# A change to a kernel

A Trainium2 kernel in raw Bass. Each change is traced through the code before it is run; then its result is given, and at the end why.

## The inputs

From the reference program:

~~~python
kernel_name = 'mk_xattn_ffn_d1_seqx_r4_51124d'
_drawn_inputs = setup_inputs
def setup_inputs(seed: int=0):
    np.random.seed(seed)
    _w = jnp.asarray
    def _rec_inputs():
        import jax
        import jax.numpy as jnp
        _rk = jax.random.key(seed)
        x = 7.22e-05 + 1 * jax.random.normal(jax.random.fold_in(_rk, 1), (2, 1024, 256), jnp.float32)
        _lenS = 1024 - jax.random.randint(jax.random.fold_in(_rk, 7), (2,), 0, max(1, 1024 // 4) + 1, jnp.int32)
        _lenS2 = 77 - jax.random.randint(jax.random.fold_in(_rk, 8), (2,), 0, max(1, 77 // 4) + 1, jnp.int32)
        _ctx_1024P = jax.random.normal(jax.random.fold_in(_rk, 11), (2, 16, 256), jnp.float32)
        _ctx_1024c = jax.random.dirichlet(jax.random.fold_in(_rk, 511), 0.3 * jnp.ones((16,), jnp.float32), (2, 77))
        _ctx_1024t = jnp.einsum('bsk,bkd->bsd', _ctx_1024c, _ctx_1024P)
        _ctx_1024t = _ctx_1024t * jax.lax.rsqrt(jnp.mean(jnp.square(_ctx_1024t)) + 1e-12) * 0.953939
        ctx_1024 = 4.13588e-05 + 0.999923 * (_ctx_1024t + 0.3 * jax.random.normal(jax.random.fold_in(_rk, 611), (2, 77, 256), jnp.float32))
        return (x, ctx_1024)
    x, ctx_1024 = _rec_inputs()
    def _L0_xattn_setup():
        import jax, jax.numpy as jnp
        import numpy as np
        N_HEAD = 16
        key = jax.random.key(seed)
        ks = jax.random.split(key, 5)
        b, l, d = (4, 512, 256)
        dh = d // N_HEAD
        return {'q': jax.random.normal(ks[0], (b, l, d), dtype=jnp.float32), 'kv': jax.random.normal(ks[1], (b, l, d), dtype=jnp.float32), 'Wq': jax.random.normal(ks[2], (d, d), dtype=jnp.float32) * 0.02, 'Wkv': jax.random.normal(ks[3], (2 * dh, d), dtype=jnp.float32) * 0.02, 'Wc': jax.random.normal(ks[4], (d, d), dtype=jnp.float32) * 0.02}
    _L0_xattn_all = _L0_xattn_setup()
    _L0_xattn_in = {k: v for k, v in _L0_xattn_all.items() if k in ('Wq', 'Wkv', 'Wc')}
    del _L0_xattn_all
    def _L0_ffn_setup():
        import jax, jax.numpy as jnp
        import numpy as np
        HIDDEN = 256
        INTER = 512
        NUM_EXPERTS = 8
        TOPK = 2
        STD = 0.02
        key = jax.random.key(seed)
        k1, k2, k3, k4 = jax.random.split(key, 4)
        return {'hidden_states': jax.random.normal(k1, (1, 512, HIDDEN), dtype=jnp.float32), 'w1': jax.random.normal(k2, (NUM_EXPERTS, 2 * INTER, HIDDEN), dtype=jnp.float32) * STD, 'w2': jax.random.normal(k3, (NUM_EXPERTS, HIDDEN, INTER), dtype=jnp.float32) * STD, 'router_w': jax.random.normal(k4, (NUM_EXPERTS, HIDDEN), dtype=jnp.float32) * STD}
    _L0_ffn_all = _L0_ffn_setup()
    _L0_ffn_in = {k: v for k, v in _L0_ffn_all.items() if k in ('w1', 'w2', 'router_w')}
    del _L0_ffn_all
    return {'x': x, 'ctx_1024': ctx_1024, 'L0_xattn_Wq': _L0_xattn_in['Wq'], 'L0_xattn_Wkv': _L0_xattn_in['Wkv'], 'L0_xattn_Wc': _L0_xattn_in['Wc'], 'L0_ffn_w1': _L0_ffn_in['w1'], 'L0_ffn_w2': _L0_ffn_in['w2'], 'L0_ffn_router_w': _L0_ffn_in['router_w']}
def setup_inputs(seed=0):
    import zlib
    import numpy as np
    out = dict(_drawn_inputs(seed))
    spreads = {}
    factors = {'L0_xattn_Wq': 8.0, 'L0_ffn_w1': 8.0, 'L0_ffn_w2': 8.0, 'L0_ffn_router_w': 8.0}
    for name, (base, spread) in spreads.items():
        noise = np.random.default_rng([zlib.crc32(name.encode()), seed]).standard_normal(out[name].shape)
        drawn = base * np.exp(spread * noise) if base else spread * noise
        out[name] = jnp.asarray(drawn.astype(out[name].dtype))
    for name, factor in factors.items():
        out[name] = (out[name] * factor).astype(out[name].dtype)
    return out
~~~

## The kernel

This version passes the check below. Parts that the changes do not touch are left out, as marked.

~~~python
from contextlib import ExitStack
import concourse.bass as bass
from concourse import mybir
F32 = mybir.dt.float32
F32R = mybir.dt.float32r
F16 = mybir.dt.float16
BF16 = mybir.dt.bfloat16
I32 = mybir.dt.int32
U32 = mybir.dt.uint32
ALU = mybir.AluOpType
ACT = mybir.ActivationFunctionType
AX = mybir.AxisListType
ds = bass.ds
P = 128
D = 256
DC = D // P
B = 2
S = 1024
T = B * S // P
HT = 4
QW = HT * P
NH = T // HT
NK = 77
H = 16
DH = D // H
SX = NK + 8
RW = D + 8
E = 8
FI = 512
FC = FI // P
BLK = 2 * S * B // P + E - 1
GR = 4
LAST = (BLK - 1) // GR
# ... lines 34 to 40 left out
EPS = 1e-5
assert DH ** -0.5 == SCALE and NC % LR == 0 and T * E == P
# ... lines 43 to 53 stand in the diff
def build(nc, x, ctxT, Wq, WqT, WkvT, Wc, WcT, routerT, w, out):
    rows = nc.dram_tensor("rows", [(T + 1) * P, RW], F32).ap()
    lows = nc.dram_tensor("lows", [NC, P, CW], BF16).ap()
    with ExitStack() as ctx:
        def sb(name, shape, dt=F32):
            return ctx.enter_context(nc.sbuf_tensor(name, shape, dt))
        def sem(name):
            return ctx.enter_context(nc.semaphore(name))
        ps = ctx.enter_context(nc.psum_tensor("ps", [P, 8, 512], F32))
# ... lines 63 to 65 left out
        iota_i = sb("iota_i", [P, H], I32)
        row_i = sb("row_i", [P, H], I32)
        blk_f = sb("blk_f", [P, BLK])
        tok_f = sb("tok_f", [P, T])
        spare = sb("spare", [P, 1])
        k128 = sb("k128", [P, T])
        desc = sb("desc", [P, NK])
# ... lines 73 to 75 left out
        ident = sb("ident", [P, P])
        tri = sb("tri", [P, P], BF16)
        ones = sb("ones", [P, P], BF16)
        sel = sb("sel", [P, H], F32R)
        slot4 = sb("slot4", [P, HT])
        X = sb("X", [P, T, D])
        WQT = sb("WQT", [P, DC, D])
# ... lines 83 to 86 left out
        kT = sb("kT", [P, B, NK])
        vv = sb("vv", [NK, B, DH])
        kb = sb("kb", [P, B, 2, HT, NK], F32R)
        vc = sb("vc", [NK, B, 32])
        cc = sb("cc", [NK, B])
        f0 = sb("f0", [P, 1])
        k0 = sb("k0", [P, 1])
        st = sb("st", [P, T, 6])
        mv = sb("mv", [P, T, 2])
        ve = sb("ve", [P, T])
        rs = sb("rs", [P, T])
        sd = sb("sd", [P, T])
        ng = sb("ng", [P, T])
        nm = sb("nm", [P, T])
        xn = sb("xn", [P, HT, D])
        m8 = sb("m8", [P, HT, 8])
        i8 = sb("i8", [P, HT, 8], U32)
# ... lines 104 to 110 stand in the diff
        rden = sb("rden", [P, HT, 4])
        oT = sb("oT", [P, HT, DC, P])
        g2 = sb("g2", [P, HT, E])
# ... lines 114 to 119 stand in the diff
        j8 = sb("j8", [P, HT, 8], U32)
        ef = sb("ef", [P, 2, HT])
        o12 = sb("o12", [P, 2, HT, E])
        pr = sb("pr", [P, 2, HT, E])
        cnt = sb("cnt", [P, HT, E], BF16)
        csum = sb("csum", [P, E])
        runs = sb("runs", [P, NH + 1, E], BF16)
# ... lines 127 to 135 left out
        tab = sb("tab", [P, P], F16)
        nb = sb("nb", [P, E])
        end = sb("end", [P, E])
        pickb = sb("pickb", [P, BLK], F16)
        eb = sb("eb", [P, BLK], I32)
        idx = sb("idx", [P, BLK], U32)
# ... lines 142 to 147 left out
        W1lo = sb("W1lo", [P, E * WC1, CW], BF16)
        qh, ql = qhl[:, :, 0], qhl[:, :, 1]
# ... lines 150 to 156 stand in the diff
        oh1 = oh[:].rearrange("p t n -> p (t n)")
        bval = oh1[:, 0:2 * HT * P].bitcast(F16).rearrange("p (n q) -> p n q", q=P)
        xyb = oh1[:, 0:D + FI]
        asel = WQT[:].rearrange("p c d -> p (c d)").bitcast(F16).rearrange("p (n q) -> p n q", q=P)
        ebc, ebn = (pT1[:, n * BLK * E:(n + 1) * BLK * E].rearrange("p (b e) -> p b e", e=E) for n in range(2))
        ebf, first, colb, tokp, idf = (pT1[:, 2 * BLK * E + n * BLK:2 * BLK * E + (n + 1) * BLK] for n in range(5))
        ce = pT1[:, 2 * BLK * E + 5 * BLK:2 * BLK * E + 5 * BLK + E * T].rearrange("p (e t) -> p e t", t=T)
# ... lines 164 to 166 left out
        CT = pT1[:, DC * D:DC * (D + B * NK)].rearrange("p (c n) -> p c n", c=DC)
        xg = xr
        x_hi, x_lo = kb1[:, 0:D], kb1[:, D:2 * D]
        y_hi, y_lo = mT[:], kb1[:, 2 * D:2 * D + FI]
        x_b = xyb[:, 0:D]
        y_b = xyb[:, D:D + FI]
        W2lo = X[:].rearrange("p t d -> p (t d)").bitcast(BF16).rearrange("p (n w) -> p n w", w=CW)
# ... lines 174 to 188 left out
        consts = sem("consts")
# ... lines 190 to 215 left out
        cnt_mm = sem("cnt_mm")
        mask = sem("mask")
# ... lines 218 to 224 stand in the diff
        ex_ok = sem("ex_ok")
        pv_mm = sem("pv_mm")
# ... lines 227 to 233 left out
        x2_ok = sem("x2_ok")
        g2_ok = sem("g2_ok")
        st2_ok = sem("st2_ok")
# ... lines 237 to 242 stand in the diff
        exr_ok = sem("exr_ok")
        rows_ok = sem("rows_ok")
        rows_out = sem("rows_out")
# ... lines 246 to 251 left out
        sl_ok = sem("sl_ok")
        hot_ok = sem("hot_ok")
        tab_mm = sem("tab_mm")
        tab_ok = sem("tab_ok")
        tot_mm = sem("tot_mm")
        rt_l = sem("rt_l")
        pickb_ok = sem("pickb_ok")
        idx_mm = sem("idx_mm")
# ... lines 260 to 278 left out
        def _(sp):
            for u in range(NH):
                sp.dma_start(X[:, u * HT:(u + 1) * HT, :], x[u * QW:(u + 1) * QW, :].rearrange("(t p) d -> p t d", p=P)
                             ).then_inc(x_in[u], 16)
                if u == 1:
                    sp.dma_start(WCN[:, :, 0:D], Wc.rearrange("(c p) n -> p c n", p=P)).then_inc(wc_in, 16)
                    sp.dma_start(WQT[:], WqT.rearrange("(c p) n -> p c n", p=P)).then_inc(wqt_in, 16)
            sp.dma_start(WC[:, :, 0:D], WcT.rearrange("(c p) n -> p c n", p=P)).then_inc(wc_in, 16)
            for e in range(E):
                sp.dma_start(raw[:, 2 + e * EC:2 + (e + 1) * EC, :], w[e * EC:(e + 1) * EC].rearrange("n p w -> p n w")
                             ).then_inc(raw_in[e], 16)
            sp.wait_ge(pad_ok, 1)
            sp.dma_start(rows[T * P:(T + 1) * P, :], xr[:, 0, :]).then_inc(rows_out, 16)
            sp.dma_start(out[T * P:(T + 1) * P, :], xr[:, 0, 0:D]).then_inc(rows_out, 16)
            def keep_lows(start, stop):
                for n in range(start, stop):
                    sp.wait_ge(low_ok, n + 1)
                    sp.dma_start(lows[n], low[:, n % LR, :]).then_inc(low_out[n % LR], 16)
            def keep_residual(v):
                sp.wait_ge(x2_ok, (v + 1) * HT)
                sp.dma_start(out[v * QW:(v + 1) * QW, :].rearrange("(t p) d -> p t d", p=P),
# ... lines 300 to 305 stand in the diff
                for j in range(LR):
                    sp.wait_ge(low_out[j], 16 * ((e + 1) * EC // LR))
            def inner_lows(v):
                sp.wait_ge(l2_mm, (v + 1) * STEPS)
                for e in range(2 * v, 2 * v + 2):
                    stored(e)
                    sp.dma_start(W1lo[:, e * WC1:(e + 1) * WC1, :],
                                 lows[e * EC:e * EC + WC1].rearrange("n p w -> p n w")).then_inc(low_in, 16)
            def outer_lows(v):
                sp.wait_ge(x2_out, 16 * (v + 1))
                sp.wait_ge(xn2_ok, (v + 1) * HT)
                for e in range(2 * v, 2 * v + 2):
                    stored(e)
                    sp.dma_start(W2lo[:, e * WC2:(e + 1) * WC2, :],
                                 lows[e * EC + WC1:(e + 1) * EC].rearrange("n p w -> p n w")).then_inc(low_in, 16)
            kept = 0
            for v in range(NH - 1):
                at = high_before(v + 1, SLOTS - 1)
# ... lines 324 to 330 stand in the diff
            keep_lows(kept, NC)
            inner_lows(NH - 1)
# ... lines 333 to 336 left out
        def _(pool):
            def iota(t, pattern, mult=0, start=0):
                pool.iota(t, pattern=pattern, base=start, channel_multiplier=mult,
# ... lines 340 to 342 left out
            iota(iota_i[:], [[0, H]], 1)
            iota(iota_h[:], [[1, P]])
            pool.memset(half[:], -0.5).then_inc(iotas, 1)
            iota(blk_f[:], [[1, BLK]])
            iota(tok_f[:], [[P, T]], 1, 1)
            iota(k128[:], [[P, T]])
            iota(desc[:], [[-1, NK]], 0, NK)
            iota(cum[:], [[1, E], [-1, E]])
            iota(spare[:], [[0, 1]], 1, T * P + 1)
            pool.wait_ge(iotas, 11)
            for u in range(NH):
# ... lines 354 to 357 left out
                pool.tensor_tensor(nm[:, here], ng[:, here], rs[:, here], ALU.mult).then_inc(nm_ok, 1)
            def splits(start, stop):
                for n in range(start, stop):
# ... lines 361 to 363 left out
                    pool.tensor_tensor(low[:, n % LR, :], raw[:, n + 2, :], W[:, n, :].bitcast(F32), ALU.subtract
                                       ).then_inc(low_ok, 1)
            done = 0
            for v in range(NH):
                until = high_before(v + 1, SLOTS - 1)
                splits(done, until)
# ... lines 370 to 375 stand in the diff
            pool.wait_ge(x2_out, 16 * NH)
            def at_rows(b):
                return bass.IndirectOffsetOnAxis(ap=idx[:, b:b + 1], axis=0)
            for b in range(BLK + GR):
                if b >= GR:
# ... lines 381 to 384 left out
                    pool.indirect_dma_start(out=out, out_offset=at_rows(c), in_=ob[:, c % GR, :], in_offset=None,
                                            compute_op=ALU.add).then_inc(sc_out, 16)
                if b < BLK:
                    pool.indirect_dma_start(out=xg[:, b % GR, :], out_offset=None, in_=rows, in_offset=at_rows(b)
                                            ).then_inc(g_in[b % GR], 16)
            pool.wait_ge(sc_out, 16 * BLK)
        @block.scalar
        def _(act):
# ... lines 393 to 396 left out
            def x_normal(u):
                act.wait_ge(nm_ok, u + 1)
                for i in range(HT):
# ... lines 400 to 402 left out
                    act.activation(xn[:, i, :], X[:, q, :], ACT.Identity, bias=nm[:, q:q + 1], scale=rs[:, q:q + 1]
# ... lines 404 to 406 left out
            act.copy(GT[:, :, :, 0:NK], ps[:, 0, 0:2 * B * NK].rearrange("p (c b n) -> p c b n", c=DC, b=B)
# ... lines 408 to 411 left out
            act.copy(vv[:], ps[0:NK, 1, 160:160 + B * DH].rearrange("p (b n) -> p b n", b=B)).then_inc(kv_out, 1)
# ... lines 413 to 431 left out
            def maxima_turned(u):
                act.wait_ge(mx_tr, u + 1)
                act.copy(mT[:], ps[:, 5, :]).then_inc(mT_ok, 1)
            def exps(u, s):
# ... lines 436 to 439 left out
                act.activation(pT[0:NK, 4 * (n % 2):4 * (n % 2) + 4, :], ps[0:NK, 0:4, :], ACT.Exp).then_inc(ex_ok, 1)
# ... lines 441 to 470 left out
            high(HIGH_HEAD[2])
            turns(3)
# ... lines 473 to 493 stand in the diff
                act.wait_ge(xh_ok, b + 1)
                act.copy(x_b, x_hi.bitcast(F32)).then_inc(xb_ok, 1)
            def result(b, j, first):
# ... lines 497 to 500 left out
                act.activation(ob[:, j, :], ps[:, 4, 0:D], ACT.Copy, scale=xg[:, j, ds(e + D, 1)]).then_inc(ob_ok, 1)
            def step(i, first, last):
                for j in range(GR if not last else BLK - i * GR):
# ... lines 504 to 506 left out
                    if not (last and b == BLK - 1):
# ... lines 508 to 518 left out
            result(BLK - 1, (BLK - 1) % GR, False)
        @block.vector
        def _(dve):
            dve.wait_ge(iotas, 5)
            dve.tensor_scalar(ident[:], iota_f[:], iota_p[:, 0:1], None, ALU.is_equal).then_inc(consts, 1)
            dve.memset(ones_f, 1.0).then_inc(consts, 1)
            dve.memset(ones[:], 1.0).then_inc(consts, 1)
            dve.tensor_scalar(tri[:], iota_f[:], iota_p[:, 0:1], None, ALU.is_gt).then_inc(consts, 1)
            dve.tensor_scalar(row_i[:], iota_i[:], 31, None, ALU.bitwise_and).then_inc(consts, 1)
            dve.tensor_scalar(iota_i[:], iota_i[:], 4, 3, ALU.logical_shift_right, ALU.bitwise_and).then_inc(consts, 1)
            dve.wait_ge(consts, 6)
            dve.tensor_tensor(sel[:], row_i[:], iota_f[:, 0:H], ALU.is_equal).then_inc(consts, 1)
            dve.tensor_tensor(slot4[:], iota_i[:, 0:HT], iota_f[:, 0:HT], ALU.is_equal).then_inc(consts, 1)
            def moments(u):
                here = slice(u * HT, (u + 1) * HT)
                dve.wait_ge(x_in[u], 16)
                for t in range(u * HT, (u + 1) * HT):
                    dve.bn_stats(st[:, t, :], X[:, t, :]).then_inc(ln_st, 1)
# ... lines 537 to 540 left out
                dve.tensor_scalar(ng[:, here], mv[:, here, 0], -1.0, None, ALU.mult).then_inc(ln_v, 1)
                dve.tensor_scalar(ve[:, here], mv[:, here, 1], EPS, None, ALU.add).then_inc(ln_v, 1)
            def picks(u):
# ... lines 544 to 546 left out
                dve.tensor_tensor(sd[:, here], ve[:, here], rs[:, here], ALU.mult).then_inc(sd_ok, 1)
                dve.wait_ge(sc_mm, u + 1)
                for i in range(HT):
                    dve.max(m8[:, i, :], sc[:, i, 0:NK]).then_inc(pick, 1)
                for i in range(HT):
                    dve.wait_ge(pick, 9 * u + i + 1)
                    dve.max_index(i8[:, i, :], m8[:, i, :], sc[:, i, 0:NK]).then_inc(pick, 1)
                dve.wait_ge(sd_ok, u + 1)
                dve.wait_ge(pick, 9 * u + 8)
                dve.tensor_tensor(x0[:, here, :], sc[:, :, NK:SX], sd[:, here].unsqueeze(2).broadcast_to([P, HT, E]),
                                  ALU.mult).then_inc(sc_used, 1)
                dve.tensor_copy(i8f[:], i8[:, :, 0]).then_inc(pick, 1)
                dve.wait_ge(pick, 9 * u + 9)
                for i in range(HT):
                    dve.tensor_scalar(oh[:, u * HT + i, :], iota_h[:, 0:NK], i8f[:, i:i + 1], None, ALU.is_equal
                                      ).then_inc(oh_ok, 1)
            def q_low(u, j):
                dve.wait_ge(qh_ok, 2 * u + j + 1)
                dve.tensor_tensor(ql[:, u, j, :], ps[:, 4 + j, :], qh[:, u, j, :].bitcast(F32), ALU.subtract
# ... lines 566 to 571 left out
            def picked(b):
                dve.wait_ge(cnt_mm, b + 1)
                dve.tensor_copy(cc[:, b:b + 1], ps[0:NK, COUNTS[b], 400:401]).then_inc(kb_ok, 1)
                chain(dve.tensor_scalar(pk, ps[:, COUNTS[b], 320:320 + NK], 0.5, None, ALU.is_ge))
                chain(dve.tensor_tensor(k1, pk, desc[:], ALU.mult))
                chain(dve.tensor_reduce(f0[:], k1, AX.X, ALU.max))
            def replaced(b):
                dve.wait_ge(kv_out, 2)
                chain(dve.scalar_tensor_tensor(k1, k1, f0[:, 0:1], kT[:, b, :], ALU.is_equal, ALU.mult))
                chain(dve.tensor_reduce(k0[:], k1, AX.X, ALU.add))
                chain(dve.tensor_scalar(un, pk, -1.0, 1.0, ALU.mult, ALU.add))
                chain(dve.tensor_tensor(k1, pk, kT[:, b, :], ALU.mult))
                chain(dve.scalar_tensor_tensor(kp, un, k0[:, 0:1], k1, ALU.mult, ALU.add))
            def spread(b):
                dve.tensor_tensor(kb[:, b, 0], kp.unsqueeze(1).broadcast_to([P, HT, NK]),
                                  slot4[:].unsqueeze(2).broadcast_to([P, HT, NK]), ALU.mult).then_inc(kb_ok, 1)
                dve.tensor_scalar(vc[:, b, 0:DH], vv[:, b, :], cc[:, b:b + 1], None, ALU.mult).then_inc(kb_ok, 1)
                dve.tensor_copy(vc[:, b, DH:DH + 1], cc[:, b:b + 1]).then_inc(kb_ok, 1)
                dve.wait_ge(kb_ok, KB * b + 2)
                for h in range(HT):
                    dve.scalar_tensor_tensor(kb[:, b, 1, h, :], kp, slot4[:, h:h + 1], kb[:, b, 0, h, :].bitcast(F32),
                                             ALU.mult, ALU.subtract).then_inc(kb_ok, 1)
# ... lines 594 to 608 stand in the diff
                dve.wait_ge(tu_mm, n + 1)
                if u and s == 0:
# ... lines 611 to 614 left out
                dve.tensor_tensor(on[:].rearrange("p t (j r o w) -> p t j r o w", j=2, r=4, o=2)[:, :, j, :, o, :],
                                  uv[:, :, :, 0:DH], rden[:].unsqueeze(3).broadcast_to([P, HT, 4, DH]), ALU.mult
                                  ).then_inc(on_ok, 1)
# ... lines 618 to 623 stand in the diff
                dve.bn_stats(st2[:, i, :], X[:, q, :]).then_inc(st2_ok, 1)
                dve.wait_ge(g2_ok, q + 1)
                dve.max(v8[:, i, :], g2[:, i, :]).then_inc(top, 1)
                dve.wait_ge(st2_ok, q + 1)
                dve.bn_aggr(mv2[:, i, :], st2[:, i, :]).then_inc(mv2_ok, 1)
                dve.wait_ge(top, TOPS * v + 2 * i + 1)
                dve.max_index(j8[:, i, :], v8[:, i, :], g2[:, i, :]).then_inc(top, 1)
# ... lines 631 to 636 stand in the diff
                dve.wait_ge(top, TOPS * v + 2 * HT + 1)
                dve.tensor_tensor(o12[:].rearrange("p k t e -> p (k t) e"),
                                  iota_f[:, 0:E].unsqueeze(1).broadcast_to([P, 2 * HT, E]),
                                  ef[:].rearrange("p k t -> p (k t)").unsqueeze(2).broadcast_to([P, 2 * HT, E]),
# ... lines 641 to 644 left out
                dve.tensor_tensor(cnt[:], o12[:, 0], o12[:, 1], ALU.add).then_inc(cnt_s, 1)
                dve.wait_ge(cnt_s, v + 1)
                dve.tensor_reduce(csum[:], cnt[:].rearrange("p t e -> p e t"), AX.X, ALU.add).then_inc(run_ok, 1)
                dve.wait_ge(run_ok, 2 * v + 1)
                dve.tensor_tensor(runs[:, v + 1, :], runs[:, v, :], csum[:], ALU.add).then_inc(run_ok, 1)
# ... lines 650 to 659 stand in the diff
            def weighed(v):
                wide = lambda a: a.unsqueeze(2).broadcast_to([P, HT, E])
                dve.wait_ge(exr_ok, v + 1)
                dve.tensor_reduce(sme[:], ex[:], AX.X, ALU.add).then_inc(weigh, 1)
                dve.wait_ge(weigh, 4 * v + 2)
# ... lines 665 to 670 stand in the diff
                done = [LINKS * v]
                def link(ins):
                    done[0] += 1
# ... lines 674 to 680 stand in the diff
                link(dve.tensor_reduce(slot[:], pr[:].rearrange("p k t e -> p (k t) e"), AX.X, ALU.add))
                link(dve.tensor_copy(sloti[:], slot[:]))
                link(dve.tensor_scalar(rmi[:], sloti[:], P - 1, None, ALU.bitwise_and))
                link(dve.tensor_scalar(bki[:], sloti[:], 7, None, ALU.logical_shift_right))
                if v:
                    dve.wait_ge(tab_mm, v)
# ... lines 687 to 693 stand in the diff
                    dve.tensor_scalar(asel[:, n, :], iota_h[:], rmf[:, n:n + 1], None, ALU.is_equal).then_inc(hot_ok, 1)
# ... lines 695 to 704 stand in the diff
                            WKV[:, :, 0:DH].unsqueeze(2).broadcast_to([P, DC, P // DH, DH])).then_inc(kv_rep, 1)
            moments(1)
            dve.wait_ge(rt_mm, 1)
            dve.wait_ge(rt_in, 16)
            dve.scalar_tensor_tensor(RT[:], ps[:, 2, 0:E].unsqueeze(1).broadcast_to([P, DC, E]), -1.0 / D, RT[:],
                                     ALU.mult, ALU.add).then_inc(rt_ok, 1)
            dve.wait_ge(rt_ok, 1)
            for b in range(B):
# ... lines 713 to 725 stand in the diff
            picks(0)
            picks(1)
            q_lows(0)
            picked(0)
            replaced(0)
# ... lines 731 to 734 left out
            maxima(0, 0)
            maxima(0, 1)
            picks(3)
            maxima(0, 2)
            q_low(3, 0)
            maxima(0, 3)
# ... lines 741 to 759 stand in the diff
                    if u >= 1 and k == 7:
# ... lines 761 to 777 stand in the diff
            def link(ins):
                links[0] += 1
# ... lines 780 to 786 stand in the diff
            link(dve.tensor_reduce(end[:], cum[:], AX.X, ALU.add))
            link(dve.tensor_tensor(ebc, blk_f[:].unsqueeze(2).broadcast_to([P, BLK, E]),
                                   end[:].unsqueeze(1).broadcast_to([P, BLK, E]), ALU.is_ge))
            link(dve.tensor_reduce(ebf, ebc, AX.X, ALU.add))
            dve.tensor_scalar(eb[:], ebf, float(E - 1), None, ALU.min).then_inc(eb_ok, 1)
            link(dve.tensor_tensor(ebn, ebc, nb[:].unsqueeze(1).broadcast_to([P, BLK, E]), ALU.mult))
            link(dve.tensor_reduce(first, ebn, AX.X, ALU.add))
            link(dve.tensor_tensor(first, blk_f[:], first, ALU.subtract))
# ... lines 795 to 801 stand in the diff
                dve.wait_ge(xh_ok, b + 1)
                dve.tensor_tensor(x_lo, ps[:, 2, 0:D], x_hi.bitcast(F32), ALU.subtract).then_inc(xl_ok, 1)
            def step(i, blocks, last):
                for j in range(blocks):
                    b = i * GR + j
                    dve.wait_ge(sg_ok, b + 1)
                    dve.tensor_tensor(yb, sg, ps[:, 1, :], ALU.mult).then_inc(y_ok, 1)
# ... lines 809 to 811 left out
                    dve.tensor_tensor(y_lo, ps[:, 3, :], y_hi.bitcast(F32), ALU.subtract).then_inc(yl_ok, 1)
# ... lines 813 to 816 left out
            step(LAST, BLK - LAST * GR, True)
        @block.tensor
        def _(pe):
            pe.wait_ge(gt_in, 32)
            for c in range(DC):
                for k in range(DC):
                    mm = pe.matmul(ps[:, 0, c * B * NK:(c + 1) * B * NK], WQ[:, k, c * P:(c + 1) * P], CT[:, k, :],
# ... lines 824 to 826 left out
            for k in range(DC):
                pe.matmul(ps[:, 1, 0:B * NK], WKR[:, k, :], CT[:, k, :],
                          start=(k == 0), stop=(k == DC - 1))
            for b in range(B):
                for k in range(DC):
                    mm = pe.matmul(ps[0:NK, 1, 160 + b * DH:160 + (b + 1) * DH], CT[:, k, b * NK:(b + 1) * NK],
# ... lines 833 to 835 left out
            pe.wait_ge(consts, 8)
# ... lines 837 to 839 left out
            def turn_x(u, g):
# ... lines 841 to 848 left out
                for i in range(2):
                    for c in range(DC):
                        mm = pe.transpose(ps[:, g, (i * DC + c) * P:(i * DC + c + 1) * P],
                                          xn[:, 2 * g + i, c * P:(c + 1) * P], ident[:])
                mm.then_inc(x_tr, 1)
            def score(u, tiles):
                for i in tiles:
# ... lines 856 to 875 left out
            def counts(b):
                pe.wait_ge(oh_ok, (b + 1) * T // B)
                if b:
                    pe.wait_ge(mT_ok, 1)
                for t in range(b * T // B, (b + 1) * T // B):
                    pe.matmul(ps[:, COUNTS[b], 320:320 + NK], ones[:], oh[:, t, :], start=(t % (T // B) == 0),
                              stop=(t % (T // B) == T // B - 1))
                for t in range(b * T // B, (b + 1) * T // B):
# ... lines 884 to 889 stand in the diff
                    pe.wait_ge(kb_ok, KB * (u // 2 + 1))
# ... lines 891 to 896 stand in the diff
                        mm = pe.matmul(ps[:, 6 + r, 0:HT * NK], part[half_, u, j, t * P:(t + 1) * P],
# ... lines 898 to 904 stand in the diff
                    pe.wait_ge(kb_ok, KB + 1)
                    pe.wait_ge(mask, CHAIN + 1)
# ... lines 907 to 916 stand in the diff
                j, o = divmod(s, 2)
                if s == 0:
                    pe.wait_ge(mT_ok, u + 1)
# ... lines 920 to 924 left out
                for m, (part, hl) in enumerate(((qh, 0), (ql, 0), (qh, 1), (None, 0))):
                    for r in range(4):
                        quad = slice(r * 32, (r + 1) * 32)
                        if part is not None:
# ... lines 929 to 935 stand in the diff
                n = u * STEPS + s
                pe.wait_ge(ex_ok, n + 1)
# ... lines 938 to 941 left out
                for r in range(4):
                    mm = pe.matmul(ps[r * 32:(r + 1) * 32, 4, :], vc[:, u // 2, :], pT[0:NK, 4 * (n % 2) + r, :],
                                   start=True, stop=True)
                mm.then_inc(pv_mm, 1)
            def turn_sums(u, s):
                n = u * STEPS + s
                pe.wait_ge(ut_ok, n + 1)
                for i in range(HT):
                    mm = pe.transpose(ps[:, 4, i * P:(i + 1) * P], uT[:, n % 2, i * P:(i + 1) * P], ident[:])
                mm.then_inc(tu_mm, 1)
# ... lines 952 to 961 stand in the diff
                    for c in range(DC):
                        mm = pe.transpose(ps[:, 5, ((i % 2) * DC + c) * P:((i % 2) * DC + c + 1) * P],
                                          on[:, i, c * P:(c + 1) * P], ident[:])
                mm.then_inc(o_tr, 1)
            def combine(v, i):
# ... lines 967 to 970 left out
                if i:
                    pe.wait_ge(x2_ok, v * HT + i)
                    pe.wait_ge(g2_ok, v * HT + i)
                for c in range(DC):
                    mm = pe.matmul(ps[:, 5, 0:RW], oT[:, i, c, :], WC[:, c, :], start=(c == 0), stop=(c == DC - 1))
                mm.then_inc(wc_mm, 1)
            def ranks(v):
# ... lines 978 to 1004 stand in the diff
                turn_x(u, 0)
                turn_x(u, 1)
# ... lines 1007 to 1027 left out
            logits(0, 0)
            score(3, (0, 1))
            logits(0, 1)
            score(3, (2, 3))
            logits(0, 2)
            project(3, 0)
            logits(0, 3)
# ... lines 1035 to 1047 stand in the diff
                        turn_heads(u - 1, k - 1)
                    if u < NH and k % 2 == 0 and k:
# ... lines 1050 to 1074 stand in the diff
            pe.wait_ge(idx_ok, 1)
            def turn_rows(j, value):
                pe.wait_ge(g_in[j], value)
                for c in range(DC):
                    mm = pe.transpose(ps[:, 2, c * P:(c + 1) * P], xg[:, j, c * P:(c + 1) * P], ident[:])
# ... lines 1080 to 1102 left out
            def turn_y(b):
                pe.wait_ge(y_ok, b + 1)
                for c in range(FC):
                    mm = pe.transpose(ps[:, 3, c * P:(c + 1) * P], yb[:, c * P:(c + 1) * P], ident[:])
# ... lines 1107 to 1138 left out
            pe.wait_ge(ob_ok, BLK - 1)
# ... lines 1140 to 1167 left out
~~~

## The check

Each version is built for the chip and then run in the instruction-level simulator with its race detector on. The run must end, and the outputs must be finite and agree with the reference within bounds. A version can fail by a data race, a semaphore race, a deadlock, NaN or inf, wrong values, a read of memory that it has not written, or a refusal by the build. The simulator fills memory that was never written with NaN and refuses most reads of bytes that still belong to an earlier tile.

## Change 1, to the kernel above

~~~diff
--- before.py
+++ after.py
@@ -43,11 +43,15 @@
 STEPS = 4
 SLOTS = 2 * STEPS
 COUNTS = (6, 5)
+LEAD = 2
 KB = 8
 CHAIN = 8
 HIGH_HEAD = (0, 0, 2, 0)
-HIGH_SLOT = (2, 1, 2, 1, 2, 1, 2, 1)
+HIGH_SLOT = (2, 2, 2, 1, 2, 1, 1, 1)
 HIGH_FIRST = sum(HIGH_HEAD)
+def ahead(u, k):
+    w, n = divmod(SLOTS * (u + 1) + k + LEAD, SLOTS)
+    return (w, n) if w < NH else None
 def high_before(u, k):
     n = HIGH_FIRST + u * sum(HIGH_SLOT) + sum(HIGH_SLOT[:k])
     return min(NC, n)
@@ -104,7 +108,7 @@
         i8f = sb("i8f", [P, HT])
         oh = sb("oh", [P, T, NK], BF16)
         x0 = sb("x0", [P, T, E])
-        mx = sb("mx", [P, HT, P])
+        mx = sb("mx", [P, HT, 2, H])
         mT = sb("mT", [P, QW], F32R)
         pT = sb("pT", [P, 8, QW])
         uT = sb("uT", [P, 2, QW])
@@ -114,6 +118,7 @@
         st2 = sb("st2", [P, HT, 6])
         mv2 = sb("mv2", [P, HT, 2])
         rs2 = sb("rs2", [P, HT])
+        nm2 = sb("nm2", [P, HT])
         xr = sb("xr", [P, HT, RW])
         xn2 = xr[:, :, 0:D]
         v8 = sb("v8", [P, HT, 8])
@@ -150,7 +155,7 @@
         pT1 = pT[:].rearrange("p n q -> p (n q)")
         xT = pT1[:, 2 * QW:2 * QW + 2 * DC * QW].rearrange("p (a c q) -> p a c q", a=2, c=DC)
         on = xn
-        ones_f = mx[:, 0, :]
+        ones_f = mx[:].rearrange("p t a h -> p (t a h)")
         WKR = oT[:, 0]
         oT1 = oT[:].rearrange("p t c q -> p (t c q)")
         pk, un, kp, k1 = (oT1[:, DC * P + n * NK:DC * P + (n + 1) * NK] for n in range(4))
@@ -218,7 +223,6 @@
         kb_ok = sem("kb_ok")
         l1_mm = sem("l1_mm")
         mx_ok = sem("mx_ok")
-        mx_rep = sem("mx_rep")
         mx_tr = sem("mx_tr")
         mT_ok = sem("mT_ok")
         l2_mm = sem("l2_mm")
@@ -237,6 +241,8 @@
         mv2_ok = sem("mv2_ok")
         v2_ok = sem("v2_ok")
         rs2_ok = sem("rs2_ok")
+        ng2_ok = sem("ng2_ok")
+        nm2_ok = sem("nm2_ok")
         xn2_ok = sem("xn2_ok")
         weigh = sem("weigh")
         lm_ok = sem("lm_ok")
@@ -300,6 +306,7 @@
                              X[:, v * HT:(v + 1) * HT, :]).then_inc(x2_out, 16)
             def keep_rows(v):
                 sp.wait_ge(rows_ok, v + 1)
+                sp.wait_ge(xn2_ok, (v + 1) * HT)
                 sp.dma_start(rows[v * QW:(v + 1) * QW, :].rearrange("(t p) d -> p t d", p=P), xr[:]
                              ).then_inc(rows_out, 16)
             def stored(e):
@@ -324,7 +331,7 @@
                 keep_lows(kept, at)
                 keep_residual(v)
                 inner_lows(v)
-                kept = high_before(v + 2, 2)
+                kept = high_before(v + 2, SLOTS - 1)
                 keep_lows(at, kept)
                 keep_rows(v)
                 outer_lows(v)
@@ -370,6 +377,10 @@
                 done = until
                 pool.wait_ge(v2_ok, v + 1)
                 pool.tensor_tensor(rs2[:], rs2[:], half[:], ALU.pow).then_inc(rs2_ok, 1)
+                pool.tensor_scalar(nm2[:], mv2[:, :, 0], -1.0, None, ALU.mult).then_inc(ng2_ok, 1)
+                pool.wait_ge(rs2_ok, v + 1)
+                pool.wait_ge(ng2_ok, v + 1)
+                pool.tensor_tensor(nm2[:], nm2[:], rs2[:], ALU.mult).then_inc(nm2_ok, 1)
             splits(done, NC)
             pool.wait_ge(idx_ok, 1)
             pool.wait_ge(rows_out, 16 * (NH + 2))
@@ -473,21 +484,31 @@
             high(HIGH_HEAD[3])
             q_highs(3)
             maxima_turned(0)
+            def x2_normal(v, tiles):
+                act.wait_ge(nm2_ok, v + 1)
+                act.wait_ge(rows_out, 32 + 16 * v)
+                for i in tiles:
+                    act.activation(xn2[:, i, :], X[:, v * HT + i, :], ACT.Identity, bias=nm2[:, i:i + 1],
+                                   scale=rs2[:, i:i + 1]).then_inc(xn2_ok, 1)
             for u in range(NH + 1):
                 for k in range(SLOTS):
                     if u < NH and k % 2 == 0:
                         exps(u, k // 2)
+                    if u + 1 < NH and k == 7:
+                        maxima_turned(u + 1)
                     if u < NH and k % 2 == 1:
                         sums_out(u, k // 2)
                     if u >= 1 and k in (1, 2):
                         heads_turned(u - 1, k - 1)
-                    if u >= 2 and k == 1:
+                    if u >= 2 and k == 3:
                         weights(u - 2)
+                        x2_normal(u - 2, (0, 1))
+                    if u >= 2 and k == 5:
+                        x2_normal(u - 2, (2, 3))
                     if u < NH:
                         high(HIGH_SLOT[k])
-                if u + 1 < NH:
-                    maxima_turned(u + 1)
             weights(NH - 1)
+            x2_normal(NH - 1, range(HT))
             def rows_in(b):
                 act.wait_ge(gx_tr, b + 1)
                 act.copy(x_hi, ps[:, 2, 0:D]).then_inc(xh_ok, 1)
@@ -594,15 +615,11 @@
             def maxima(u, k):
                 t, j = divmod(k, 2)
                 dve.wait_ge(l1_mm, u * SLOTS + k + 1)
-                if u and k == 0:
-                    dve.wait_ge(mx_tr, u)
-                dve.tensor_reduce(mx[:, t, j * 8:j * 8 + 8].rearrange("p (r h) -> p r h", r=2),
+                if u >= 2 and k == 0:
+                    dve.wait_ge(mx_tr, u - 1)
+                dve.tensor_reduce(mx[:, t, u % 2, j * 8:j * 8 + 8].rearrange("p (r h) -> p r h", r=2),
                                   ps[:, 6:8, 0:HT * NK].rearrange("p r (h n) -> p r h n", n=NK),
                                   AX.X, ALU.max, negate=True).then_inc(mx_ok, 1)
-                if k == SLOTS - 1:
-                    dve.wait_ge(mx_ok, (u + 1) * SLOTS)
-                    dve.tensor_copy(mx[:].rearrange("p t (r h) -> p t r h", r=4)[:, :, 1:4, 0:H],
-                                    mx[:, :, 0:H].unsqueeze(2).broadcast_to([P, HT, 3, H])).then_inc(mx_rep, 1)
             def normalise(u, s):
                 n = u * STEPS + s
                 j, o = divmod(s, 2)
@@ -618,6 +635,8 @@
             def residual(v, i):
                 q = v * HT + i
                 dve.wait_ge(wc_mm, q + 1)
+                if v and i == 0:
+                    dve.wait_ge(nm2_ok, v)
                 dve.tensor_tensor(X[:, q, :], X[:, q, :], ps[:, 5, 0:D], ALU.add).then_inc(x2_ok, 1)
                 dve.tensor_tensor(g2[:, i, :], ps[:, 5, D:RW], x0[:, q, :], ALU.add).then_inc(g2_ok, 1)
                 dve.wait_ge(x2_ok, q + 1)
@@ -631,6 +650,8 @@
             TOPS = 2 * HT + 2
             def choose(v):
                 dve.wait_ge(mv2_ok, (v + 1) * HT)
+                if v:
+                    dve.wait_ge(xn2_ok, v * HT)
                 dve.tensor_scalar(rs2[:], mv2[:, :, 1], EPS, None, ALU.add).then_inc(v2_ok, 1)
                 dve.wait_ge(top, TOPS * v + 2 * HT)
                 dve.tensor_copy(ef[:], j8[:, :, 0:2].rearrange("p t k -> p k t")).then_inc(top, 1)
@@ -650,10 +671,6 @@
             def scaled(v):
                 wide = lambda a: a.unsqueeze(2).broadcast_to([P, HT, E])
                 dve.wait_ge(rs2_ok, v + 1)
-                dve.wait_ge(rows_out, 32 + 16 * v)
-                for i in range(HT):
-                    dve.tensor_scalar(xn2[:, i, :], X[:, v * HT + i, :],
-                                      mv2[:, i, 0:1], rs2[:, i:i + 1], ALU.subtract, ALU.mult).then_inc(xn2_ok, 1)
                 dve.tensor_tensor(lm[:], g2[:], v8[:, :, 0:1].broadcast_to([P, HT, E]), ALU.subtract).then_inc(weigh, 1)
                 dve.wait_ge(weigh, 4 * v + 1)
                 dve.tensor_tensor(lm[:], lm[:], wide(rs2[:]), ALU.mult).then_inc(lm_ok, 1)
@@ -665,6 +682,7 @@
                 dve.reciprocal(sme[:], sme[:]).then_inc(weigh, 1)
                 dve.tensor_tensor(ex[:], ex[:], cnt[:], ALU.mult).then_inc(weigh, 1)
                 dve.wait_ge(weigh, 4 * v + 4)
+                dve.wait_ge(rows_out, 32 + 16 * v)
                 dve.tensor_tensor(xr[:, :, D:RW], ex[:], wide(sme[:]), ALU.mult).then_inc(rows_ok, 1)
             LINKS = 6
             def places(v):
@@ -674,7 +692,7 @@
                     ins.then_inc(rt_l, 1)
                     dve.wait_ge(rt_l, done[0])
                 dve.wait_ge(pre_mm, v + 1)
-                rank = ps[:, 5, 320:320 + HT * E].rearrange("p (t e) -> p t e", e=E)
+                rank = ps[:, 6, 320:320 + HT * E].rearrange("p (t e) -> p t e", e=E)
                 for k in range(2):
                     dve.tensor_tensor(pr[:, k], o12[:, k], rank, ALU.mult).then_inc(sl_ok, 1)
                 dve.wait_ge(sl_ok, 2 * v + 2)
@@ -687,7 +705,8 @@
                 link(dve.tensor_copy(rmf[:], rmi[:]))
                 link(dve.scalar_tensor_tensor(colf[:], ef[:].rearrange("p k t -> p (k t)"), float(T), bki[:],
                                               ALU.mult, ALU.add))
-                for n in range(2 * HT):
+            def hots(v, start, stop):
+                for n in range(start, stop):
                     i = n % HT
                     dve.tensor_scalar(bval[:, n, :], iota_h[:], colf[:, n:n + 1], tok_f[:, v * HT + i:v * HT + i + 1],
                                       ALU.is_equal, ALU.mult).then_inc(hot_ok, 1)
@@ -695,10 +714,10 @@
             def table(v):
                 dve.wait_ge(tab_mm, v + 1)
                 if v == 0:
-                    dve.tensor_copy(tab[:], ps[:, 5, 320:320 + P]).then_inc(tab_ok, 1)
+                    dve.tensor_copy(tab[:], ps[:, 7, 320:320 + P]).then_inc(tab_ok, 1)
                 else:
                     dve.wait_ge(tab_ok, v)
-                    dve.tensor_tensor(tab[:], ps[:, 5, 320:320 + P], tab[:], ALU.add).then_inc(tab_ok, 1)
+                    dve.tensor_tensor(tab[:], ps[:, 7, 320:320 + P], tab[:], ALU.add).then_inc(tab_ok, 1)
             moments(0)
             dve.wait_ge(kv_in, 16)
             dve.tensor_copy(WKR.rearrange("p c (s w) -> p c s w", w=DH),
@@ -713,13 +732,12 @@
                 dve.tensor_copy(GT[:, :, b, NK:SX], RT[:]).then_inc(gx_ok, 1)
             moments(2)
             moments(3)
-            dve.memset(mx[:], 0.0).then_inc(consts, 1)
             dve.memset(vc[:], 0.0).then_inc(consts, 1)
             dve.memset(runs[:], 0.0).then_inc(consts, 1)
             dve.wait_ge(iotas, 11)
             dve.tensor_scalar(lt8[:], cum[:], 0.0, None, ALU.is_ge).then_inc(consts, 1)
             dve.memset(xr[:], 0.0).then_inc(pad_ok, 1)
-            dve.wait_ge(consts, 12)
+            dve.wait_ge(consts, 11)
             def q_lows(u):
                 q_low(u, 0)
                 q_low(u, 1)
@@ -741,19 +759,21 @@
             q_low(3, 1)
             for k in range(4, SLOTS):
                 maxima(0, k)
+            for k in range(LEAD):
+                maxima(1, k)
             for u in range(NH + 1):
                 for k in range(SLOTS):
-                    if u + 1 < NH:
-                        maxima(u + 1, k)
+                    if ahead(u, k):
+                        maxima(*ahead(u, k))
                     if u >= 1 and k == 0:
                         normalise(u - 1, STEPS - 1)
                     if u < NH and k % 2 == 0 and k:
                         normalise(u, k // 2 - 1)
+                    if u == 0 and k == 2:
+                        picked(1)
                     if u == 0 and k == 3:
-                        picked(1)
+                        replaced(1)
                     if u == 0 and k == 4:
-                        replaced(1)
-                    if u == 0 and k == 5:
                         spread(1)
                     if u >= 1 and 3 <= k <= 6:
                         residual(u - 1, k - 3)
@@ -761,17 +781,22 @@
                         choose(u - 1)
                     if u >= 2:
                         v = u - 2
-                        if k == 0:
+                        if k == 1:
                             places(v)
-                        if k == 1:
+                        if k == 2:
                             scaled(v)
-                        if k == 2:
+                            hots(v, 0, 2)
+                        if k == 3:
+                            hots(v, 2, 4)
+                        if k == 5:
                             weighed(v)
+                            hots(v, 4, 8)
                         if k == 7:
                             table(v)
             v = NH - 1
             places(v)
             scaled(v)
+            hots(v, 0, 8)
             table(v)
             weighed(v)
             links = [LINKS * NH]
@@ -780,7 +805,7 @@
                 ins.then_inc(rt_l, 1)
                 dve.wait_ge(rt_l, links[0])
             dve.wait_ge(tot_mm, 1)
-            link(dve.tensor_tensor(ce, ps[:, 6, 360:360 + E].unsqueeze(2).broadcast_to([P, E, T]),
+            link(dve.tensor_tensor(ce, ps[:, 5, 360:360 + E].unsqueeze(2).broadcast_to([P, E, T]),
                                    k128[:].unsqueeze(1).broadcast_to([P, E, T]), ALU.is_gt))
             link(dve.tensor_reduce(nb[:], ce, AX.X, ALU.add))
             link(dve.tensor_tensor(cum[:], lt8[:], nb[:].unsqueeze(1).broadcast_to([P, E, E]), ALU.mult))
@@ -795,7 +820,7 @@
             link(dve.scalar_tensor_tensor(colb, ebf, float(T), first, ALU.mult, ALU.add))
             dve.tensor_scalar(pickb[:], colb, iota_p[:, 0:1], None, ALU.is_equal).then_inc(pickb_ok, 1)
             dve.wait_ge(idx_mm, 1)
-            link(dve.tensor_copy(tokp, ps[:, 7, 400:400 + BLK]))
+            link(dve.tensor_copy(tokp, ps[:, 4, 400:400 + BLK]))
             link(dve.tensor_scalar(idf, tokp, 0.0, spare[:, 0:1], ALU.is_equal, ALU.mult))
             dve.scalar_tensor_tensor(idx[:], tokp, -1.0, idf, ALU.add, ALU.add).then_inc(idx_ok, 1)
             def rows_low(b):
@@ -884,6 +909,7 @@
                     mm = pe.matmul(ps[0:NK, COUNTS[b], 400:401], oh[:, t, :], ones[:, 0:1], start=(t % (T // B) == 0),
                                    stop=(t % (T // B) == T // B - 1))
                 mm.then_inc(cnt_mm, 1)
+            ranked, placed = [0], [0]
             def logits(u, k):
                 t, j = divmod(k, 2)
                 if u % 2 == 0 and k == 0:
@@ -891,6 +917,10 @@
                 pe.wait_ge(ql_ok, 2 * u + j + 1)
                 if u or k:
                     pe.wait_ge(mx_ok, u * SLOTS + k)
+                if ranked[0]:
+                    pe.wait_ge(sl_ok, 2 * ranked[0])
+                if placed[0]:
+                    pe.wait_ge(tab_ok, placed[0])
                 for n, (part, hl) in enumerate(((qh, 0), (ql, 0), (qh, 1))):
                     for r in range(2):
                         half_ = slice(r * 64, (r + 1) * 64)
@@ -898,7 +928,7 @@
                                        kb[half_, u // 2, hl].rearrange("p h n -> p (h n)"), start=(n == 0), stop=(n == 2))
                 mm.then_inc(l1_mm, 1)
             def turn_maxima(u):
-                pe.wait_ge(mx_rep, u + 1)
+                pe.wait_ge(mx_ok, SLOTS * (u + 1))
                 if u == 0:
                     pe.wait_ge(ql_ok, 2 * NH)
                 if u == 1:
@@ -907,10 +937,9 @@
                 if u >= 2:
                     pe.wait_ge(g2_ok, (u - 1) * HT)
                     pe.wait_ge(x2_ok, (u - 1) * HT)
-                if u >= 3:
-                    pe.wait_ge(tab_ok, u - 2)
                 for i in range(HT):
-                    mm = pe.transpose(ps[:, 5, i * P:(i + 1) * P], mx[:, i, :], ident[:])
+                    for g in range(4):
+                        mm = pe.matmul(ps[g * 32:g * 32 + H, 5, i * P:(i + 1) * P], mx[:, i, u % 2, :], ident[:], start=True, stop=True)
                 mm.then_inc(mx_tr, 1)
             def scores_turned(u, s):
                 n = u * STEPS + s
@@ -929,7 +958,7 @@
                             keys, rhs = kb[quad, u // 2, hl, (2 * r + o) % 4, :], part[quad, u, j, :]
                         else:
                             h = j * 8 + 2 * r + o
-                            keys, rhs = sel[quad, h:h + 1].broadcast_to([32, NK]), mT[quad, :]
+                            keys, rhs = sel[r * 32:r * 32 + H, h:h + 1].broadcast_to([H, NK]), mT[r * 32:r * 32 + H, :]
                         mm = pe.matmul(ps[0:NK, r, :], keys, rhs, start=(m == 0), stop=(m == 3))
                 mm.then_inc(l2_mm, 1)
             def sums(u, s):
@@ -952,10 +981,11 @@
             def turn_heads(v, g):
                 pe.wait_ge(on_ok, (v + 1) * STEPS)
                 if g == 0:
-                    if v:
-                        pe.wait_ge(sl_ok, 2 * v)
+                    if v + 1 < NH:
+                        pe.wait_ge(mT_ok, v + 2)
                     else:
-                        pe.wait_ge(mT_ok, 2)
+                        pe.wait_ge(x2_ok, v * HT)
+                        pe.wait_ge(g2_ok, v * HT)
                 else:
                     pe.wait_ge(oT_ok, 2 * v + 1)
                 for i in range(2 * g, 2 * g + 2):
@@ -978,27 +1008,32 @@
                 pe.wait_ge(cnt_s, v + 1)
                 if v:
                     pe.wait_ge(run_ok, 2 * v)
-                if v + 2 < NH:
-                    pe.wait_ge(mT_ok, v + 3)
+                if ahead(v + 2, 0):
+                    w, n = ahead(v + 2, 0)
+                    pe.wait_ge(mx_ok, SLOTS * w + n + 1)
                 else:
-                    pe.wait_ge(tab_ok, v)
-                pe.matmul(ps[:, 5, 320:320 + HT * E], tri[:], cnt[:].rearrange("p t e -> p (t e)"), start=True, stop=False)
-                pe.matmul(ps[:, 5, 320:320 + HT * E].rearrange("p (t e) -> p t e", e=E), ones[:],
+                    pe.wait_ge(mx_ok, SLOTS * NH)
+                ranked[0] = v + 1
+                pe.matmul(ps[:, 6, 320:320 + HT * E], tri[:], cnt[:].rearrange("p t e -> p (t e)"), start=True, stop=False)
+                pe.matmul(ps[:, 6, 320:320 + HT * E].rearrange("p (t e) -> p t e", e=E), ones[:],
                           runs[:, v, :].unsqueeze(1).broadcast_to([P, HT, E]), start=False, stop=False)
                 for i in range(HT - 1):
-                    mm = pe.matmul(ps[:, 5, 320 + (i + 1) * E:320 + HT * E].rearrange("p (t e) -> p t e", e=E), ones[:],
+                    mm = pe.matmul(ps[:, 6, 320 + (i + 1) * E:320 + HT * E].rearrange("p (t e) -> p t e", e=E), ones[:],
                                    cnt[:, i, :].unsqueeze(1).broadcast_to([P, HT - 1 - i, E]),
                                    start=False, stop=(i == HT - 2))
                 mm.then_inc(pre_mm, 1)
             def place(v):
                 pe.wait_ge(hot_ok, 4 * HT * (v + 1))
-                if v + 1 < NH:
-                    pe.wait_ge(x2_ok, (v + 2) * HT)
-                    pe.wait_ge(g2_ok, (v + 2) * HT)
+                if ahead(v + 2, SLOTS - 2):
+                    w, n = ahead(v + 2, SLOTS - 2)
+                    pe.wait_ge(mx_ok, SLOTS * w + n + 1)
                 else:
-                    pe.wait_ge(sl_ok, 2 * NH)
+                    pe.wait_ge(mx_ok, SLOTS * NH)
+                if v:
+                    pe.wait_ge(tab_ok, v)
+                placed[0] = v + 1
                 for n in range(2 * HT):
-                    mm = pe.matmul(ps[:, 5, 320:320 + P], bval[:, n, :], asel[:, n, :], start=(n == 0),
+                    mm = pe.matmul(ps[:, 7, 320:320 + P], bval[:, n, :], asel[:, n, :], start=(n == 0),
                                    stop=(n == 2 * HT - 1))
                 mm.then_inc(tab_mm, 1)
             def turns(u):
@@ -1035,13 +1070,21 @@
             project(3, 1)
             for k in range(4, SLOTS):
                 logits(0, k)
+            logits(1, 0)
             turn_maxima(0)
+            logits(1, 1)
             for u in range(NH + 1):
                 for k in range(SLOTS):
+                    if u + 1 < NH and k == 7:
+                        turn_maxima(u + 1)
                     if u < NH and k % 2 == 0:
                         scores_turned(u, k // 2)
-                    if u + 1 < NH:
-                        logits(u + 1, k)
+                    if u >= 2 and k == 1:
+                        ranks(u - 2)
+                    if u >= 2 and k == 7:
+                        place(u - 2)
+                    if ahead(u, k):
+                        logits(*ahead(u, k))
                     if u < NH and k % 2 == 1:
                         sums(u, k // 2)
                     if u >= 1 and k in (1, 2):
@@ -1050,25 +1093,20 @@
                         turn_sums(u, k // 2 - 1)
                     if u >= 1 and k == 0:
                         turn_sums(u - 1, STEPS - 1)
-                    if u == 0 and k == 2:
+                    if u == 0 and k == 1:
                         counts(1)
                     if u >= 1 and 3 <= k <= 6:
                         combine(u - 1, k - 3)
-                    if u >= 2 and k == 0:
-                        ranks(u - 2)
-                    if u >= 2 and k == 7:
-                        place(u - 2)
-                if u + 1 < NH:
-                    turn_maxima(u + 1)
             v = NH - 1
             ranks(v)
             pe.wait_ge(run_ok, 2 * NH)
-            pe.wait_ge(mx_ok, SLOTS * NH)
-            pe.matmul(ps[:, 6, 360:360 + E], ones[:], runs[:, NH, :], start=True, stop=True).then_inc(tot_mm, 1)
+            pe.wait_ge(x2_ok, T)
+            pe.wait_ge(g2_ok, T)
+            pe.matmul(ps[:, 5, 360:360 + E], ones[:], runs[:, NH, :], start=True, stop=True).then_inc(tot_mm, 1)
             place(v)
             pe.wait_ge(tab_ok, NH)
             pe.wait_ge(pickb_ok, 1)
-            pe.matmul(ps[:, 7, 400:400 + BLK], tab[:], pickb[:], start=True, stop=True).then_inc(idx_mm, 1)
+            pe.matmul(ps[:, 4, 400:400 + BLK], tab[:], pickb[:], start=True, stop=True).then_inc(idx_mm, 1)
             pe.wait_ge(hi_ok, NC)
             pe.wait_ge(low_in, 16 * 2 * E)
             pe.wait_ge(eb_ok, 1)
~~~

### Trace

1. The hunks, in the diff's order:
   - Constants: `LEAD = 2`, the new `ahead`, and a `HIGH_SLOT` whose sum goes from 12 to 13.
   - `mx` becomes [P, 4, 2, 16], 128 floats as before. `nm2` is new, 16 bytes. `ones_f` becomes the flattened `mx`.
   - Semaphores: `mx_rep` goes; `ng2_ok` and `nm2_ok` come.
   - SP: `keep_rows` also waits `xn2_ok`; `kept` moves on to `high_before(v + 2, SLOTS - 1)`.
   - Pool: computes `nm2` from `mv2` and `rs2`.
   - ACT: `x2_normal` writes `xn2`; `maxima_turned(u + 1)` moves into k = 7; `weights` moves to k = 3.
   - DVE: `maxima` double-buffered; `residual` and `choose` gain waits; `scaled` loses the normalisation; ranks are read from bank 6, the table from bank 7; `hots` split out; `consts` total 11; order of the main loop changed.
   - PE: `logits` gains waits on `sl_ok` and `tab_ok`; `turn_maxima` is four matmuls per tile into bank 5; `scores_turned` contracts 16 rows in its `sel` matmul; `turn_heads`, `ranks` and `place` have new waits, `ranks` and `place` also new banks; the total goes to bank 5, the index matmul to bank 4.

2. Sizes. T = 2·1024/128 = 16, HT = 4, so NH = 4 and SLOTS = 8. `ahead(u, k)` is divmod(8(u+1) + k + 2, 8), and None once w reaches 4. Thus ahead(0,0) = (1,2), ahead(0,6) = (2,0), ahead(1,6) = (3,0), ahead(2,0) = (3,2), ahead(2,1) = (3,3), ahead(2,5) = (3,7), ahead(2,6) = None. Before the loop, `logits(1, 0)` and `logits(1, 1)` pair with `for k in range(LEAD): maxima(1, k)`. Every (u, k) appears once and in order.

3. Does the double-buffered `mx` lose an ordering? `maxima(u, 0)` for u ≥ 2 waits `mx_tr` ≥ u − 1, so turn_maxima(u − 2), the last reader of that half, has finished. `turn_maxima(u)` waits `mx_ok` ≥ 8(u+1), all eight reductions. At u = 0, k = 7 it reads maxima(1,7), which DVE issues at k = 5. Order holds in both directions.

4. Can `maxima_turned` read unwritten PSUM? The matmuls write partitions 32g to 32g+15 of bank 5, and the copy takes all 128. Before this, `q_low` read `ps[:, 4 + j, :]`, with j = 1 covering all of bank 5, so the other rows hold older finite data. `scores_turned` then takes only `mT[r * 32:r * 32 + H, :]`, and `sel` is 1 where (p & 31) == h, so row h is among the 16. The unused rows never reach a product.

5. Operand rules for the new matmul: stationary [128,16] and moving [128,128], both fp32, output starting at partition 0, 32, 64 or 96, within one bank. The Trainium skill gives those as the column tile starts. Each matmul has `start=True`, which clears bits over its own quadrant only, and no group stays open. Legal.

6. Who owns bank 5? turn_maxima(1) waits `kb_ok` 9 and `mask` 9, the reads in picked(1). picked(1) issues at DVE u = 0, k = 2, before PE reaches k = 7. turn_heads(1, 0) waits `mT_ok` 3, after the copy of turn_maxima(2); turn_heads(3, 0) waits `x2_ok` and `g2_ok` 12. turn_maxima(2) waits both at 4, supplied by residual(0, 3) at u = 1, k = 6. Covered.

7. `consts`: eight, then the memsets of `vc` and `runs` and `lt8`, gives 11, which the printed wait asks for. `ones_f` is overwritten by maxima(0, 0) after `dve.wait_ge(rt_mm, 1)`; its reader's lines are left out, so nothing more is said of it.

8. Now the new waits in `logits`. `ranks(v)` sets `ranked[0] = v + 1` while the PE stream is being emitted, and every later `logits` emits `pe.wait_ge(sl_ok, 2 * ranked[0])`. Which logits follow ranks(0)? On PE at u = 2, k = 1 the order is:
   - `if u >= 2 and k == 1: ranks(u - 2)`
   - `if ahead(u, k): logits(*ahead(u, k))`

   ranks(0) waits `mx_ok` ≥ 8·3 + 2 + 1 = 27, met once maxima(3,2) is done at DVE u = 2, k = 0. It then writes bank 6. Next comes logits(3, 3), which waits `mx_ok` ≥ 27 and `sl_ok` ≥ 2.

9. Who brings `sl_ok` to 2? Only the two `dve.tensor_tensor(pr[:, k], o12[:, k], rank, ALU.mult).then_inc(sl_ok, 1)` in `places(v)`; the following `dve.wait_ge(sl_ok, 2 * v + 2)` confirms two per v. places(0) stands on DVE at u = 2, k = 1. Is it before or after that slot's maxima?

   The DVE loop body opens with `if ahead(u, k): maxima(*ahead(u, k))`, and places comes last, under `if u >= 2:` / `if k == 1: places(v)`. So DVE at u = 2, k = 1 issues maxima(3, 3) first. That waits `l1_mm` ≥ 3·8 + 3 + 1 = 28.

10. Could `l1_mm` reach 28 otherwise? Each logits call increments it once; 27 calls precede logits(3, 3): eight each for u = 0, 1, 2, and (3,0) to (3,2). The 28th is logits(3, 3) itself. So PE waits `sl_ok` 2, which DVE gives only after maxima(3, 3), which waits for the matmul PE is holding back. Each engine's waits sit in its own in-order instruction stream, so neither can step past. A closed cycle, with no timing in it.

11. Is PE or DVE stopped earlier? At u = 0 and 1 `ranked[0]` is 0, so no `sl_ok` wait is emitted. logits(2,0) at u = 0, k = 6 needs `kb_ok` 16, from spread(1) at DVE k = 4. choose(0) has v = 0, so no `xn2_ok` wait. Pool reaches `nm2` after `v2_ok`, given by choose(0) at u = 1, k = 7, and residual(1, 0) waits `nm2_ok` 1 only at u = 2, k = 3. Nothing printed stops either queue before u = 2, k = 1.

12. The same suspicion for `place`: it stands at PE k = 7 before logits, while table(0) follows maxima on DVE at k = 7. ahead(2, 7) is None, so no logits carries the `tab_ok` wait. That one does not bite; the `ranks` one does, because ahead(2, 1) is (3, 3).

13. Weighing: the buffer, bank and count changes traced are ordered by printed lines. The cycle PE logits(3, 3) → `sl_ok` → DVE places(0) behind maxima(3, 3) → `l1_mm` → PE logits(3, 3) is met on every schedule. The forecast is that the run stops there, before any output is complete.

Verdict before the run: it deadlocks (chance of passing: 3 in 100).

### Result

The version deadlocked.

~~~text
DeadlockException: Deadlock detected!
simulate(): machine quiescent with 26 timeline(s) still parked — deadlock:
  core 0 I-136: parked on SemWait { wait: SyncWait { sync_type: semaphore, id: 118, ant_name: Some("low_ok"), wait_mode: sem_ge_imm, wait_value: Some(29), wait_reg: None }, receive_overhead_ns: 0 }
  core 0 I-1825: parked on SemWait { wait: SyncWait { sync_type: semaphore, id: 153, ant_name: Some("l1_mm"), wait_mode: sem_ge_imm, wait_value: Some(28), wait_reg: None }, receive_overhead_ns: 7 }
  core 0 I-3075: parked on SemWait { wait: SyncWait { sync_type: semaphore, id: 187, ant_name: Some("sl_ok"), wait_mode: sem_ge_imm, wait_value: Some(2), wait_reg: None }, receive_overhead_ns: 29 }
[cut]
~~~

## Trying a fix

Steps 8 to 10 found this cycle: `l1_mm` 28 holds DVE in maxima(3, 3), `sl_ok` 2 holds PE in logits(3, 3). places(0) must precede that maximum; the end of DVE's k = 0 suits, since `ranks` waits only for maxima(3, 2).

~~~diff
--- before.py
+++ after.py
@@ -782,5 +782,5 @@
                     if u >= 2:
                         v = u - 2
-                        if k == 1:
+                        if k == 0:
                             places(v)
                         if k == 2:
~~~

DVE now issues maxima(3, 2), normalise(1, 3) and places(0). PE supplies `pre_mm` 1 after logits(3, 2) and turn_sums(1, 3), needing only `mx_ok` 27, so `sl_ok` reaches 2 before maxima(3, 3). places(1) and places(2) need `tab_mm` 1 and 2, from the previous u's k = 7. No count or space changes. The remaining risk is a race or a wrong value that the deadlock hid, perhaps at a left-out line; a pass is likelier. Chance of passing: 77 in 100.

The patched version passed the check.

The pass confirms the move of `places` to `k == 0`, which cures the fault and keeps the change's aims; the patched version was not run on a chip. The vector engine gives up issuing maxima(3, 3) ahead of places(0). "must precede that maximum" is false: `ranks` could follow the slot's `logits`, waiting `mx_ok` 28. "waits only for maxima(3, 2)" and "needing only `mx_ok` 27" omit `cnt_s` 1.

## Why change 1 failed

The deciding rule comes from the code: each engine's waits stand in its own program order, so an increment that follows a wait there cannot help to meet it. Before the change `logits` carried no wait on `sl_ok`, and the ranks lay in bank 5, away from the logits. The Trainium skill's page on debugging hangs lists unsatisfiable semaphore waits as a cause, so a chip would hang too (not run).

The trace in hindsight. The forecast was right, by the right cause. Steps 8 to 10 decided it, and their counts hold.

Step 1 is false in "whose sum goes from 12 to 13": 2+2+2+1+2+1+1+1 is 12, so `high_before` has the same totals per `u` and only the spread over slots changes. It is also false in "128 floats as before": `mx` was [P, HT, P], 512 floats per partition, and shrinks to 128; only `ones_f` keeps its 128. The cycle rests on neither.

Step 12 holds: `ahead(2, 6)` and later are None, so no `logits` carries the `tab_ok` wait. The failing run bears out step 11 as far as `l1_mm` 28, and the patched version's pass shows that no other deadlock lay behind this one.

Step 7 leaves the reader of `ones_f` to left-out lines; the cycle does not rest on it.

To carry over. When a wait is switched on by a variable set while code is emitted, find the first call that carries each value of it. Then check that the engine supplying the increment does not first wait, in its own program order, on that call's result or on anything issued behind that call, whether directly or through another engine.
